# A change to a kernel

A Trainium2 kernel in raw Bass. Each change is traced through the code before it is run; then its result is given, and at the end why.

## The inputs

From the reference program:

~~~python
kernel_name = 'mk_perceiver_d2_seqx_r4_fcc7f2'
~~~

The reference program's inputs, by name, type and shape:

~~~text
x: float32 [32, 64, 256]
ctx_1024: float32 [32, 256, 256]
itok_BxS_0_511: int32 [32, 64]
fside_SxS2_0: float32 [64, 256]
L0_xattn_w_kv_comp: float32 [256, 64]
L0_xattn_w_q_down: float32 [256, 96]
L0_xattn_w_q_up: float32 [96, 1024]
L0_xattn_w_q_rope: float32 [96, 1024]
L0_xattn_w_k_up: float32 [64, 1024]
L0_xattn_w_k_rope: float32 [64, 64]
L0_xattn_w_v_up: float32 [64, 1024]
L0_xattn_w_out: float32 [1024, 256]
L0_attn_W_in: float32 [1024, 256]
L0_attn_conv_w: float32 [512, 4]
L0_attn_conv_b: float32 [512]
L0_attn_W_x: float32 [96, 512]
L0_attn_W_dt: float32 [512, 64]
L0_attn_b_dt: float32 [512]
L0_attn_A_log: float32 [512, 16]
L0_attn_Dp: float32 [512]
L0_attn_W_out: float32 [256, 512]
L0_ffn_gate_w: float32 [64, 256]
L0_ffn_gate_b: float32 [64]
L0_ffn_w1: float32 [64, 176, 256]
L0_ffn_w2: float32 [64, 256, 176]
L0_ffn_w3: float32 [64, 176, 256]
L0_ffn_ws1: float32 [352, 256]
L0_ffn_ws2: float32 [256, 352]
L0_ffn_ws3: float32 [352, 256]
L1_xattn_Wq: float32 [16, 256, 16]
L1_xattn_bq: float32 [16, 16]
L1_xattn_Wk: float32 [16, 256, 16]
L1_xattn_bk: float32 [16, 16]
L1_xattn_Wv: float32 [16, 256, 16]
L1_xattn_bv: float32 [16, 16]
L1_xattn_Wo: float32 [256, 256]
L1_xattn_bo: float32 [256]
L1_attn_Wq: float32 [256, 256]
L1_attn_Wk: float32 [256, 256]
L1_attn_Wv: float32 [256, 256]
L1_attn_Wo: float32 [256, 256]
L1_ffn_w_router: float32 [256, 64]
L1_ffn_b_router: float32 [64]
L1_ffn_we_gate: float32 [64, 256, 128]
L1_ffn_we_up: float32 [64, 256, 128]
L1_ffn_we_down: float32 [64, 128, 256]
L1_ffn_ws_gate: float32 [256, 128]
L1_ffn_ws_up: float32 [256, 128]
L1_ffn_ws_down: float32 [128, 256]
~~~

## The kernel

This version passes the check below. Parts that the changes do not touch are left out, as marked.

~~~python
from contextlib import ExitStack
import numpy as np
import concourse.bass as bass
from concourse import mybir
F32 = mybir.dt.float32
I32 = mybir.dt.int32
U32 = mybir.dt.uint32
BF16 = mybir.dt.bfloat16
ALU = mybir.AluOpType
ACT = mybir.ActivationFunctionType
AX_X = mybir.AxisListType.X
P = 128
B, S, D = 32, 64, 256
SK = 256
T = B * S
NT = T // P
KD = D // P
H = 16
LN_EPS = 1e-5
NEG = -1.0e30
HD, KVC, QC, RD = 64, 64, 96, 64
LOOK = 3
KROWS = B * SK
DI, NST, DTR, KC = 512, 16, 64, 4
NCH = DI // P
GT = 512
NG = T // GT
# ... lines 28 to 33 left out
NB1 = T * K1 // P + E
SLOTS1 = NB1 * P
DROPPED = 1.0e6
HK = 16
class Stage:
    def __init__(self, nc, name):
        self.nc, self.name, self.ctx, self.sems = nc, name, ExitStack(), {}
    def sb(self, name, shape, dt=F32):
        return self.ctx.enter_context(self.nc.sbuf_tensor(f"{self.name}_{name}", shape, dt))
    def ps(self, name, shape):
        return self.ctx.enter_context(self.nc.psum_tensor(f"{self.name}_{name}", shape, F32))
    def sem(self, name, u=0):
        if (name, u) not in self.sems:
            self.sems[name, u] = self.nc.alloc_semaphore(f"{self.name}_{name}{u}")
# ... lines 48 to 64 stand in the diff
            v.bn_stats(self.stats[:, t, :], X[:, t, :]).then_inc(st.sem("bn"), 1)
        v.wait_ge(st.sem("bn"), NT)
        s = self.stats
        v.tensor_tensor(self.tmp[:, 0, :], s[:, :, 1], s[:, :, 4], ALU.add).then_inc(st.sem("ln"), 1)
        v.tensor_tensor(self.tmp[:, 1, :], s[:, :, 1], s[:, :, 4], ALU.subtract).then_inc(st.sem("ln"), 1)
        v.tensor_tensor(self.rstd[:, :], s[:, :, 2], s[:, :, 5], ALU.add).then_inc(st.sem("ln"), 1)
        v.wait_ge(st.sem("ln"), 3)
        v.tensor_scalar(self.mean[:, :], self.tmp[:, 0, :], 0.5, None, ALU.mult).then_inc(st.sem("ln"), 1)
        v.scalar_tensor_tensor(self.tmp[:, 1, :], self.tmp[:, 1, :], 0.25, self.tmp[:, 1, :],
                               ALU.mult, ALU.mult).then_inc(st.sem("ln"), 1)
        v.tensor_scalar(self.rstd[:, :], self.rstd[:, :], 1.0 / D, LN_EPS, ALU.mult, ALU.add).then_inc(st.sem("ln"), 1)
        v.wait_ge(st.sem("ln"), 6)
        v.tensor_tensor(self.tmp[:, 0, :], self.rstd[:, :], self.tmp[:, 1, :], ALU.add).then_inc(st.sem("ln_var"), 1)
        v.wait_ge(st.sem("ln_std"), 1)
        v.reciprocal(self.rstd[:, :], self.tmp[:, 1, :]).then_inc(st.sem("ln_rstd"), 1)
        v.wait_ge(st.sem("ln_rstd"), 1)
    def scalar_std(self, a):
# ... lines 82 to 87 stand in the diff
        v.tensor_scalar(self.xs[:, u, :], X[:, t, :], self.mean[:, bass.ds(t, 1)],
                        self.rstd[:, bass.ds(t, 1)], ALU.subtract, ALU.mult).then_inc(st.sem("xs_ready", u), 1)
    def tensor_tile(self, pe, p, u):
        st = self.st
        pe.wait_ge(st.sem("xs_ready", u), p + 1)
        if self.shared:
            pe.wait_ge(st.sem("xnT_ready", 1 - u), p + u)
        else:
            pe.wait_ge(st.sem("xnT_ready", u), p)
        for k in range(KD):
            mm = pe.transpose(self.banks[u][:, k * P:(k + 1) * P], self.xs[:, u, k * P:(k + 1) * P], self.e["ident"][:, :])
        mm.then_inc(st.sem("xs_free", u), 1)
    def scalar_tile(self, a, p, u, out):
        st = self.st
        a.wait_ge(st.sem("xs_free", u), p + 1)
        carry_waits(a, st.sem("passed_act"))
        a.activation(out, self.banks[u][:, 0:D].rearrange("p (k n) -> p k n", k=KD), ACT.Copy).then_inc(st.sem("xnT_ready", u), 1)
def pipelined(eng, front, back, n=NT // 2):
    front(0, 0)
    with eng.Fori(0, n - 1) as p:
# ... lines 108 to 114 left out
def in_steps(eng, parts, n, R, order=None):
    lag = len(parts) - 1
    assert n > lag // R
    def step(p, j, begun=lag + 1, over=0):
        for i in order or range(lag + 1):
            a = j + lag - i
            if parts[i] and over <= i < begun:
                parts[i](p + a // R, a % R)
    for j in range(-lag, 0):
        step(0, j, begun=lag + j + 1)
    rounds = n - 1 - (lag - 1) // R if lag else n
    with eng.Fori(0, rounds) as p:
# ... lines 127 to 130 left out
def carry_waits(eng, passed):
    eng.sem_inc(passed, 1)
def stage_mla(nc, e, d):
    st = Stage(nc, "a")
    sb, ps, sem = st.sb, st.ps, st.sem
    X, ident = e["X"], e["ident"]
    table = d["key_table"]
    W2 = KVC + RD
    with st.ctx:
        kcompT, krope = sb("kcompT", [KVC, D]), sb("krope", [KVC, RD])
        qup, kup, vup, wout = (sb("qup", [HD, H, QC]), sb("kup", [HD, H, KVC]),
# ... lines 142 to 149 left out
        rows = sb("rows", [P, 2, NT])
# ... lines 151 to 159 left out
        ln = LayerNorm(st, e)
# ... lines 161 to 175 left out
        LOADS = [(kcompT[:, :], d["kcompT"]), (krope[:, :], d["krope"]), (qup[:, :, :], d["qup"]),
# ... lines 177 to 181 left out
        W_ALL = 16 * len(LOADS)
# ... lines 183 to 185 left out
        with nc.Block() as block:
            @block.sync
            def _(sp):
                for dst, src in LOADS:
                    sp.dma_start(dst, src).then_inc(sem("weights"), 16)
                with sp.Fori(0, NT // 2) as p:
                    for u in range(2):
                        sp.wait_ge(sem("keys_done", u), p)
                        sp.dma_start(c[:, u], ctx_v[2 * p + u]).then_inc(sem("ctx", u), 16)
            @block.tensor
            def _(pe):
                pe.wait_ge(sem("weights"), W_ALL)
# ... lines 198 to 224 left out
                def mean(p, u):
# ... lines 226 to 234 left out
            def _(a):
# ... lines 236 to 251 left out
                def mean(p, u):
# ... lines 253 to 272 left out
                v.wait_ge(sem("weights"), W_ALL)
# ... lines 274 to 311 left out
        with nc.Block() as block:
            @block.gpsimd
            def _(g):
# ... lines 315 to 317 left out
                    carry_waits(g, sem("passed_pool"))
# ... lines 319 to 322 left out
                def weighted(p, u):
# ... lines 324 to 334 left out
            def _(pe):
# ... lines 336 to 339 left out
                    pe.wait_ge(sem("xnT_ready", u), p + 1)
# ... lines 341 to 349 left out
                def turn(p, u):
# ... lines 351 to 360 left out
                    pe.wait_ge(sem("x_added"), t)
# ... lines 362 to 366 left out
            def _(a):
# ... lines 368 to 379 left out
                def turned(p, u):
                    a.wait_ge(sem("ol_free", u), p + 1)
                    a.activation(oT[:, u].rearrange("p n c -> p (n c)"), psm[:, :, :].rearrange("p n c -> p (n c)"), ACT.Copy).then_inc(sem("oT"), 1)
                in_steps(a, [front, exps, turned], NT // 2, 2)
            @block.vector
            def _(v):
                def front(p, u):
                    v.wait_ge(sem("kg", u), 48 * p)
                    v.tensor_copy(idxt[:, u, 0:LOOK], idx[:, :, bass.ds(2 * p + u, 1)].rearrange("p j o -> p (j o)")).then_inc(sem("idxt", u), 1)
                    ln.vector_tile(v, p, u)
                def scores(p, u):
# ... lines 391 to 393 left out
                    v.tensor_tensor(kra[:, u, 0], kk, bc(cosq[:, None, :], [P, LOOK, RD]), ALU.mult).then_inc(sem("kra", u), 1)
                    v.tensor_tensor(kra[:, u, 1, :, 0:hf], kk[:, :, hf:RD], bc(sinq[:, None, 0:hf], [P, LOOK, hf]), ALU.mult).then_inc(sem("kra", u), 1)
                    v.tensor_tensor(kra[:, u, 1, :, hf:RD], kk[:, :, 0:hf], bc(sinq[:, None, hf:RD], [P, LOOK, hf]), ALU.mult).then_inc(sem("kra", u), 1)
# ... lines 397 to 401 left out
                    for j in range(LOOK):
                        for h in range(H):
                            ins = v.tensor_tensor_reduce(prod[:, j, h, :], q[:, u, h, :], kg[:, u, j, :], 1.0, 0.0, ALU.mult, ALU.add,
                                                         sc[:, u, h, j:j + 1])
                    ins.then_inc(sem("sdot", u), 1)
                    v.wait_ge(sem("sdot", u), p + 1)
                    s3 = sc[:, u, :, 0:LOOK]
                    v.scalar_tensor_tensor(s3, s3, SCALE, bc(seen[:, bass.ds(t, 1), :], [P, H, LOOK]),
# ... lines 410 to 413 left out
                    v.tensor_tensor(s3, s3, bc(mx[:, u, 0, :, None], [P, H, LOOK]), ALU.subtract).then_inc(sem("shifted", u), 1)
# ... lines 415 to 419 left out
                    v.tensor_tensor(s3, s3, bc(mx[:, u, 2, :, None], [P, H, LOOK]), ALU.mult).then_inc(sem("probs", u), 1)
                def added(p, u):
                    t = 2 * p + u
                    v.wait_ge(sem("y_done"), t + 1)
                    v.tensor_tensor(X[:, bass.ds(t, 1), :].rearrange("p o d -> p (o d)"), X[:, bass.ds(t, 1), :].rearrange("p o d -> p (o d)"),
                                    aux[:, 0:D], ALU.add).then_inc(sem("x_added"), 1)
                in_steps(v, [front, scores, None, added], NT // 2, 2)
def stage_mamba(nc, e, d):
    st = Stage(nc, "b")
    sb, ps, sem = st.sb, st.ps, st.sem
# ... lines 430 to 702 stand in the diff
    X, ident = e["X"], e["ident"]
    capped = layer == 0
    K = K0 if capped else K1
    NB_ = E if capped else NB1
    BW, NBW = (IH, 2) if capped else (F1, 1)
    NSB = SB0 if capped else 1
    slot_tok, xn, y = d[f"slot_tok{layer}"], d[f"xn{layer}"], d[f"y{layer}"]
# ... lines 710 to 712 left out
    with st.ctx:
        xnT = sb("xnT", [P, KD, T])
# ... lines 715 to 719 left out
        with r.ctx:
# ... lines 721 to 724 left out
            ln = LayerNorm(r, e, r.ps("psT2", [P, 512]))
# ... lines 726 to 732 left out
            before = r.sb("before", [P, NT + 1, E])
# ... lines 734 to 744 left out
            sgs, hs = r.sb("sgs", [BW, 2, GT]), r.sb("hs", [BW, NSB, GT])
            psl = r.ps("psl", [P, NT, E])
            psc = r.ps("psc", [P, NT, E])
            pst = r.ps("pst", [P, NT, E])
            pgu = [t[:, :, :].rearrange("p (k t) e -> p k (t e)", k=2) for t in (psl, pst)]
            LOADS = [(gw[:, :, :], d[f"m{layer}_gw"]), (gb[:, :], d[f"m{layer}_gb"].partition_broadcast(P)),
                     (iota[:, :], d["iota_e"].partition_broadcast(P)), (ltri[:, :], d["ltri"]), (ones[:, :], d["ones"]),
                     (base[:, :], d["slot_base"].partition_broadcast(P)), (iotab[:, :], d["iota_b"]), (tokid[:, :], d["tokid"])]
            W_ALL = 16 * len(LOADS)
            with nc.Block() as block:
# ... lines 755 to 814 left out
                def _(a):
                    ln.scalar_std(a)
                    def rows(p, u):
# ... lines 818 to 859 left out
                def _(v):
                    n_step = [0]
                    def step(ins):
                        n_step[0] += 1
                        ins.then_inc(rs("chain"), 1)
                        v.wait_ge(rs("chain"), n_step[0])
# ... lines 866 to 883 left out
                    else:
# ... lines 885 to 888 left out
                        for t in range(NT):
                            for k in range(NGR):
                                ins = v.max(gt8[:, t, k, :], sel[:, t, 8 * k:8 * k + 8])
                        step(ins)
                        step(v.tensor_tensor(gs[:, :, :], gt8[:, :, :, 0], gt8[:, :, :, 1], ALU.add))
                        for t in range(NT):
                            ins = v.max(top[:, t, :], gs[:, t, :])
                        step(ins)
                        for t in range(NT):
                            ins = v.max_index(topi[:, t, :], top[:, t, :], gs[:, t, :])
# ... lines 899 to 907 left out
                    for t in range(NT):
                        ins = v.max(top[:, t, :], sel[:, t, :])
                    step(ins)
                    for t in range(NT):
                        ins = v.max_index(topi[:, t, :], top[:, t, :], sel[:, t, :])
# ... lines 913 to 947 left out
                    for k in range(K):
                        ins = v.tensor_tensor(pr[:, :, k, :], oh[:, :, k, :], sc[:, :, :], ALU.mult)
# ... lines 950 to 962 left out
                    with v.Fori(0, NG) as g:
# ... lines 964 to 970 left out
                            v.tensor_tensor(hs[:, n, :], sgs[:, s, :], pgu[s][0:BW, 1, :], ALU.mult).then_inc(rs("hs", s), 1)
                        for t in range(4):
                            v.wait_ge(rs("out", t % 2), 2 * g + t // 2 + 1)
                            carry_waits(v, rs("passed_dve"))
                            xt = X[:, bass.ds(4 * g + t, 1), :].rearrange("p o d -> p (o d)")
                            v.tensor_tensor(xt, xt, ln.banks[t % 2][:, 0:D], ALU.add).then_inc(rs("x_added", t % 2), 1)
        x = Stage(nc, f"m{layer}x")
        xs = x.sem
        with x.ctx:
# ... lines 980 to 991 left out
            NR = NB_ // R
            def used(p, j):
                return (R // 2) * p + j // 2
            with nc.Block() as block:
                @block.sync
                def _(sp):
                    sp.dma_start(tabi[:, :, :], slot_tok.rearrange("(n r p) o -> r n (p o)", p=P, r=TR)).then_inc(xs("table"), 16)
                    def weights(p, j):
# ... lines 1000 to 1024 left out
                def _(pe):
# ... lines 1026 to 1029 left out
                    def turn(p, j):
# ... lines 1031 to 1056 left out
                def _(a):
                    def rows(p, j):
# ... lines 1059 to 1062 left out
                    def gate(p, j):
# ... lines 1064 to 1075 left out
                def _(v):
# ... lines 1077 to 1081 left out
                    def gated(p, j):
                        u = j % 2
                        v.wait_ge(xs("sg", u), used(p, j) + 1)
                        v.wait_ge(xs("y_done", u), used(p, j))
                        v.tensor_tensor(hT[:, u], sg[:, u], psh[u][0:BW, 1], ALU.mult).then_inc(xs("hT", u), 1)
# ... lines 1087 to 1131 left out
def stage_cross(nc, e, d):
    st = Stage(nc, "x")
    sb, ps, sem = st.sb, st.ps, st.sem
    X, ident = e["X"], e["ident"]
    F2, HP, NR = 2, H // 2, 4
    ISC = float(HK) ** -0.5
    with st.ctx:
# ... lines 1139 to 1142 left out
        xnT, qT = sb("xnT", [P, KD, T]), sb("qT", [P, F2, T])
# ... lines 1144 to 1151 left out
        LOADS = [(wq[:, :, :], d["x_wq"]), (wk[:, :, :], d["x_wk"]), (wv[:, :, :], d["x_wv"]), (wo[:, :, :], d["x_wo"]),
                 (bq[:, :], d["x_bq"]), (bk[:, :], d["x_bk"]), (bv[:, :], d["x_bv"]), (bo[:, :], d["x_bo"]),
                 (one[:, :], d["ones"][0:1, :]), (maskr[0:S, :], d["x_mask"]), (maskr[S:P, :], d["x_mask"]), (bm[:, :], d["pair_mask"])]
        W_ALL = 16 * len(LOADS)
# ... lines 1156 to 1162 left out
                def _(sp):
                    for dst, src in LOADS:
                        sp.dma_start(dst, src).then_inc(qs("weights"), 16)
                    sp.wait_ge(qs("weights"), W_ALL)
# ... lines 1167 to 1193 left out
                def _(v):
                    ln.vector_stats(v)
                    with v.Fori(0, NT // 2) as p:
                        for u in range(2):
                            ln.vector_tile(v, p, u)
# ... lines 1199 to 1214 left out
            def _(sp):
                ctx_v = d["ctxT"].rearrange("(g b) p k n -> g b p k n", b=2)
                with sp.Fori(0, NT) as p:
                    for u in range(2):
                        sp.wait_ge(sem("v_done", u), p)
                        sp.dma_start(c[:, u], ctx_v[bass.ds(p, 1), u].rearrange("o p k n -> (o p) k n")
                                     ).then_inc(sem("ctx", u), 16)
# ... lines 1222 to 1225 left out
                    carry_waits(g, sem("passed_pool"))
# ... lines 1227 to 1237 left out
                def step(p, u, joined, ahead):
                    if ahead:
                        queries(p + 1, u)
                    if u == 0:
                        probs(p, 1)
                    elif ahead:
                        probs(p + 1, 0)
# ... lines 1245 to 1281 left out
                def project(p):
                    pe.wait_ge(sem("taken0"), 2 * p + 2)
                    pe.matmul(psP[1][:, 0:D], one[:, :], bo[:, :], start=True, stop=False)
                    for f in range(F2):
                        mm = pe.matmul(psP[1][:, 0:D], oT[:, f, :], wo[:, f, :], start=False, stop=(f == F2 - 1))
                    mm.then_inc(sem("y_done"), 1)
# ... lines 1288 to 1296 left out
                        pe.wait_ge(sem("x_added"), p)
# ... lines 1298 to 1368 left out
                    carry_waits(v, sem("passed_dve"))
# ... lines 1370 to 1417 left out
                    carry_waits(v, sem("passed_dve"))
                    xt = X[:, bass.ds(p, 1), :].rearrange("p o d -> p (o d)")
                    v.tensor_tensor(xt, xt, psP[1][:, 0:D], ALU.add).then_inc(sem("x_added"), 1)
                schedule(v, start, step, finish)
def stage_self(nc, e, d):
    st = Stage(nc, "s")
    sb, ps, sem = st.sb, st.ps, st.sem
    X, ident = e["X"], e["ident"]
# ... lines 1426 to 1431 left out
        xnT = sb("xnT", [P, KD, T])
# ... lines 1433 to 1449 left out
                def _(sp):
                    for dst, src in LOADS:
                        sp.dma_start(dst, src).then_inc(qs("weights"), 16)
                    sp.wait_ge(qs("weights"), W_ALL)
# ... lines 1454 to 1530 left out
                    carry_waits(g, sem("passed_pool"))
# ... lines 1532 to 1539 left out
                def step(p, u, joined, ahead):
                    g.wait_ge(sem("o_done", u), p)
                    carry_waits(g, sem("passed_pool"))
                    g.tensor_tensor(vb[:, u], bc(vall[:, bass.ds(2 * p + u, 1), :], [P, 2, D]), bc(hm[:, :, None], [P, 2, D]),
                                    ALU.mult).then_inc(sem("v_ready", u), 1)
                    if ahead:
                        queries(p + 1, u)
# ... lines 1547 to 1568 left out
                def project(p, u, last=False):
                    pe.wait_ge(sem("oT"), 2 * p + u + 1)
                    if not last:
                        pe.wait_ge(sem("pT", 1), 2 * p + u + 2)
                    for f in range(F2):
                        mm = pe.matmul(psP[:, 1, 0:D], oT[:, f, :], wo[:, f, :], start=(f == 0), stop=(f == F2 - 1))
                    mm.then_inc(sem("y_done"), 1)
# ... lines 1576 to 1583 left out
                        pe.wait_ge(sem("x_added"), t - 1)
# ... lines 1585 to 1637 left out
                    carry_waits(v, sem("passed_dve"))
# ... lines 1639 to 1675 left out
                    carry_waits(v, sem("passed_dve"))
                    xt = X[:, bass.ds(t, 1), :].rearrange("p o d -> p (o d)")
                    v.tensor_tensor(xt, xt, psP[:, 1, 0:D], ALU.add).then_inc(sem("x_added"), 1)
# ... lines 1679 to 1682 left out
        X = ctx.enter_context(nc.sbuf_tensor("X", [P, NT, D], F32))
        ident = ctx.enter_context(nc.sbuf_tensor("ident", [P, P], F32))
# ... lines 1685 to 1689 left out
            def _(sp):
                sp.dma_start(X[:, :, :], d["x"].rearrange("(t p) d -> p t d", p=P)).then_inc(loaded, 16)
                sp.dma_start(ident[:, :], d["ident"]).then_inc(loaded, 16)
                sp.wait_ge(loaded, 32)
# ... lines 1694 to 1698 left out
            def _(sp):
                sp.dma_start(out.rearrange("(t p) d -> p t d", p=P), X[:, :, :]).then_inc(stored, 16)
                sp.wait_ge(stored, 16)
# ... lines 1702 to 1798 left out
~~~

## The check

Each version is built for the chip and then run in the instruction-level simulator with its race detector on. The run must end, and the outputs must be finite and agree with the reference within bounds. A version can fail by a data race, a semaphore race, a deadlock, NaN or inf, wrong values, a read of memory that it has not written, or a refusal by the build. The simulator fills memory that was never written with NaN and refuses most reads of bytes that still belong to an earlier tile.

## Change 1, to the kernel above

~~~diff
--- before.py
+++ after.py
@@ -48,17 +48,14 @@
         return self.sems[name, u]
 def bc(ap, shape):
     return ap.broadcast_to(shape)
-class LayerNorm:
-    def __init__(self, st, e, other=None):
+class RowStats:
+    def __init__(self, st, e):
         self.st, self.e = st, e
         self.stats = st.sb("stats", [P, NT, 6])
         self.mean = st.sb("mean", [P, NT])
         self.rstd = st.sb("rstd", [P, NT])
         self.tmp = st.sb("lntmp", [P, 2, NT])
-        self.xs = st.sb("xs", [P, 2, D])
-        self.psT = st.ps("psT", [P, 512])
-        self.shared = other is None
-        self.banks = [self.psT, self.psT if other is None else other]
+        self.bias = st.sb("lnbias", [P, NT])
     def vector_stats(self, v):
         st, X = self.st, self.e["X"]
         for t in range(NT):
@@ -82,6 +79,15 @@
         st = self.st
         a.wait_ge(st.sem("ln_var"), 1)
         a.activation(self.tmp[:, 1, :], self.tmp[:, 0, :], ACT.Sqrt).then_inc(st.sem("ln_std"), 1)
+    def vector_bias(self, v):
+        v.scalar_tensor_tensor(self.bias[:, :], self.mean[:, :], -1.0, self.rstd[:, :], ALU.mult, ALU.mult).then_inc(self.st.sem("ln_bias"), 1)
+class LayerNorm(RowStats):
+    def __init__(self, st, e, other=None):
+        RowStats.__init__(self, st, e)
+        self.xs = st.sb("xs", [P, 2, D])
+        self.psT = st.ps("psT", [P, 512])
+        self.shared = other is None
+        self.banks = [self.psT, self.psT if other is None else other]
     def vector_tile(self, v, p, u):
         st, X, t = self.st, self.e["X"], 2 * p + u
         v.wait_ge(st.sem("xs_free", u), p)
@@ -430,273 +436,326 @@
     X, ident = e["X"], e["ident"]
     NB, CQ = GT // S, 2
     NQ = NST // CQ
-    HB, DB = 8, 4
-    PG, PD = NQ * NCH // HB, NQ * NCH // DB
+    NU = NQ * NCH
+    HB, DB = 4, 3
     LP = S + KC - 1
     with st.ctx:
         win = sb("win", [P, KD, 2 * DI])
         convw, convb = sb("convw", [P, NCH, KC]), sb("convb", [P, NCH])
+        cdiag = sb("cdiag", [P, NCH, KC, P])
         wx = sb("wx", [P, NCH, DTR + 2 * NST])
         wdt, bdt = sb("wdt", [DTR, DI]), sb("bdt", [P, NCH])
         A, Dp = sb("A", [P, NCH, NST]), sb("Dp", [P, NCH])
         wout = sb("wout", [P, NCH, D])
-        pso = ps("pso", [P, 512])
-        ln = LayerNorm(st, e, pso)
-        xnT = sb("xnT", [P, KD, T])
+        ln = RowStats(st, e)
+        xs = sb("xs", [P, 2, D])
+        xnT = sb("xnT", [P, KD, GT])
         xcp = sb("xcp", [P, NCH, NB, LP])
-        xz = sb("xz", [P, 2, 2 * NCH, GT])
+        xc = sb("xc", [P, 2, NCH, GT])
+        z = sb("z", [P, NCH, GT])
         th = sb("th", [P, NCH, GT])
-        delta, dx = sb("delta", [P, 2, NCH, GT]), sb("dx", [P, 2, NCH, GT])
+        delta = sb("delta", [P, 2, NCH, GT])
         dbc = sb("dbc", [DTR + 2 * NST, GT])
-        bcb = sb("bcb", [P, 2, 2, CQ, GT])
+        bcb = sb("bcb", [P, 2, NST, GT])
         dA = sb("dA", [P, DB, CQ, GT])
         h = sb("h", [P, HB, CQ, GT])
         yz = sb("yz", [P, NCH, GT])
-        psy = ps("psy", [P, NCH, GT])
+        pdx = ps("pdx", [P, 2, GT])
+        pbx = ps("pbx", [P, CQ, GT])
+        psy = ps("psy", [P, 2, GT])
         psw = ps("psw", [P, 2, GT])
         LOADS = [(win[:, :, :], d["b_win"]), (convw[:, :, :], d["b_convw"]), (convb[:, :], d["b_convb"]),
                  (wx[:, :, :], d["b_wx"]), (wdt[:, :], d["b_wdt"]), (bdt[:, :], d["b_bdt"]),
                  (A[:, :, :], d["b_alog"]), (Dp[:, :], d["b_dp"]), (wout[:, :, :], d["b_wout"])]
         W_ALL = 16 * len(LOADS)
         rows = d["bc_rows"]
-        PER = (7, 6)
-        def buf(t, g):
-            v = t[:, bass.ds(g % 2, 1)]
-            return v.rearrange("p o c n -> p (o c) n")
-        def wait_bank(eng, name, g, r, more):
-            eng.wait_ge(sem(name, r % 2), PER[r % 2] * g + r // 2 + more)
-        NP = 15
-        TENSOR_AT = (8, 9, 10, 12, 12, 12, 13, 13, None, 18, 21, 21, 22, 23, None)
-        SCALAR_AT = (11, 12, 13, 13, 16, 17, 18, 21, 21, 23, 28, 28, 31, 31, 31)
-        VECTOR_AT = (12, 13, 16, 17) + (None,) * 11
-        POOL_AT = (None,) * 14 + (31,)
-        STEPS, FIRST = NQ * NCH, 8
-        TENSOR_TAIL = (None,) * 4 + (33, 33, 36, 37)
-        VECTOR_TAIL = (30, 31, 31, 32, 36, 37, 39, 39)
-        NO_TAIL = (None,) * 8
-        def interleave(eng, piece, step, tail, at, tail_at):
-            def tails(g, i):
-                for r in range(8):
-                    if tail_at[r] == i:
-                        tail(g, r)
-            for r in range(NP):
-                if at[r] is not None:
-                    piece(0, r)
-            for i in range(FIRST):
-                step(0, i)
-            with eng.Fori(0, NG - 1) as g:
-                for i in range(FIRST, STEPS):
-                    step(g, i)
-                    tails(g, i)
-                    for r in range(NP):
-                        if at[r] == i:
-                            piece(g + 1, r)
-                for i in range(FIRST):
-                    step(g + 1, i)
-                    tails(g, STEPS + i)
-            for i in range(FIRST, STEPS):
-                step(NG - 1, i)
-                tails(NG - 1, i)
-            for i in range(FIRST):
-                tails(NG - 1, STEPS + i)
+        PE_AT = {"T": (9, 9, 10, 10), "X": (12, 13, 14, 15), "V": (14, 15, 16, 17), "B": (20,), "D": (22, 22, 23, 23)}
+        ACT_AT = {"N": (8, 8, 9, 9), "T": (10, 10, 11, 11), "X": (13, 14, 15, 16), "V": (15, 16, 17, 18), "S": (19,), "B": (21,),
+                  "D": (23, 23, 24, 24), "L": (25,)}
+        PE_OWN = {"Z": (3, 4, 5, 6)}
+        ACT_OWN = {"Z": (4, 5, 6, 7), "G": (8,)}
+        O_PE, O_DVE, YZ, PDX, POOL_ADD = (4, 5, 6, 7), (6, 7, 8, 9), 2, 3, 27
+        def due(table, i):
+            return [(n, r) for n, at in table.items() for r in range(len(at)) if at[r] == i]
+        turn = {}
+        for n, r in [(n, r) for n in PE_AT for r in range(len(PE_AT[n]))]:
+            turn[n, 0, r] = len(turn)
+        for g in range(NG + 1):
+            for i in range(NU):
+                for n, r in due(PE_OWN, i) if g < NG else ():
+                    turn[n, g, r] = len(turn)
+                for r in range(4):
+                    if O_PE[r] == i and g > 0:
+                        turn["O", g - 1, r] = len(turn)
+                for n, r in due(PE_AT, i) if g < NG - 1 else ():
+                    turn[n, g + 1, r] = len(turn)
+        def bank(name, g, r):
+            return turn[name, g, r] % 2, turn[name, g, r] // 2
+        def pe_takes(pe, name, g, r):
+            s, k = bank(name, g, r)
+            if k:
+                pe.wait_ge(sem("psw_free", s), k)
+            return s
+        def reader_takes(eng, name, g, r):
+            s, k = bank(name, g, r)
+            eng.wait_ge(sem("psw_ready", s), k + 1)
+            return s
+        def taken(eng, name, g, r):
+            s, k = bank(name, g, r)
+            eng.wait_ge(sem("psw_free", s), k + 1)
         with nc.Block() as block:
             @block.sync
             def _(sp):
                 for dst, src in LOADS:
                     sp.dma_start(dst, src).then_inc(sem("weights"), 16)
-                def load(g, nq, first=False):
-                    if nq == 0:
-                        sp.wait_ge(sem("rows_stored"), 16 * (g + 1))
-                    if not first:
-                        last = NCH * (nq - 1) - 1
-                        sp.wait_ge(sem("hc", last % HB), PG * g + last // HB + 1)
-                    for k in range(2):
-                        src = rows[bass.ds(g, 1), k * NST + CQ * nq:k * NST + CQ * nq + CQ, :].rearrange("o n t -> (o n t)")
-                        sp.dma_start(bcb[:, nq % 2, k].rearrange("p n t -> p (n t)"), src.partition_broadcast(P)).then_inc(sem("bcast", nq % 2), 16)
-                load(0, 0, True)
-                load(0, 1, True)
-                with sp.Fori(0, NG - 1) as g:
-                    for nq in range(2, NQ):
-                        load(g, nq)
-                    load(g + 1, 0)
-                    load(g + 1, 1)
-                for nq in range(2, NQ):
-                    load(NG - 1, nq)
+                for g in range(NG):
+                    sp.wait_ge(sem("rows_stored"), 16 * (g + 1))
+                    for nq in range(NQ):
+                        if g:
+                            sp.wait_ge(sem("hc"), NU * g - NQ + nq + 1)
+                        for k in range(2):
+                            src = rows[g:g + 1, k * NST + CQ * nq:k * NST + CQ * nq + CQ, :].rearrange("o n t -> (o n t)")
+                            sp.dma_start(bcb[:, k, CQ * nq:CQ * nq + CQ].rearrange("p n t -> p (n t)"), src.partition_broadcast(P)
+                                         ).then_inc(sem("bcast", nq), 16)
             @block.tensor
             def _(pe):
-                with pe.Fori(0, NT // 2) as p:
-                    for u in range(2):
-                        ln.tensor_tile(pe, p, u)
-                for u in range(2):
-                    pe.wait_ge(sem("xnT_ready", u), NT // 2)
-                pe.wait_ge(sem("weights"), W_ALL)
-                def piece(g, r):
-                    if r < 8:
-                        wait_bank(pe, "psw_free", g, r, 0)
+                def piece(name, g, r):
+                    if name == "T":
+                        pe.wait_ge(sem("xs", r % 2), 2 * g + r // 2 + 1)
+                        s = pe_takes(pe, name, g, r)
                         for k in range(KD):
-                            mm = pe.matmul(psw[:, r % 2, :], win[:, k, r * P:(r + 1) * P], xnT[:, k, bass.ds(GT * g, GT)],
-                                           start=(k == 0), stop=(k == KD - 1))
-                        mm.then_inc(sem("psw_ready", r % 2), 1)
-                    elif r == 9:
+                            mm = pe.transpose(psw[:, s, k * P:(k + 1) * P], xs[:, r % 2, k * P:(k + 1) * P], ident[:, :])
+                    elif name in "XZ":
+                        for t in range(4):
+                            taken(pe, "T", g, t)
+                        pe.wait_ge(sem("weights"), W_ALL)
+                        s, c = pe_takes(pe, name, g, r), r + NCH * (name == "Z")
+                        for k in range(KD):
+                            mm = pe.matmul(psw[:, s, :], win[:, k, c * P:(c + 1) * P], xnT[:, k, :], start=(k == 0), stop=(k == KD - 1))
+                    elif name == "V":
+                        taken(pe, "X", g, r)
+                        pe.wait_ge(sem("pads"), 2)
+                        pe.wait_ge(sem("cdiag"), NCH * KC)
+                        s = pe_takes(pe, name, g, r)
+                        for k in range(KC):
+                            mm = pe.matmul(psw[:, s, :], cdiag[:, r, k, :], xcp[:, r, :, k:k + S], start=(k == 0), stop=(k == KC - 1))
+                    elif name == "B":
                         pe.wait_ge(sem("silu"), g + 1)
-                        wait_bank(pe, "psw_free", g, 8, 0)
+                        s = pe_takes(pe, name, g, r)
                         for c in range(NCH):
-                            mm = pe.matmul(psw[0:DTR + 2 * NST, 0, :], wx[:, c, :], buf(xz, g)[:, c, :], start=(c == 0), stop=(c == NCH - 1))
-                        mm.then_inc(sem("psw_ready", 0), 1)
-                    elif 10 <= r < 14:
-                        c = r - 10
-                        pe.wait_ge(sem("dbc"), g + 1)
-                        wait_bank(pe, "psw_free", g, 9 + c, 0)
-                        pe.matmul(psw[:, (9 + c) % 2, :], wdt[:, c * P:(c + 1) * P], dbc[0:DTR, :], start=True, stop=True
-                                  ).then_inc(sem("psw_ready", (9 + c) % 2), 1)
-                def step(g, i):
-                    s, c, nq = i % HB, i % NCH, i // NCH
-                    if nq == 0:
-                        pe.wait_ge(sem("y", c), g)
-                    pe.wait_ge(sem("hc", s), PG * g + i // HB + 1)
-                    for j in range(CQ):
-                        mm = pe.matmul(psy[:, c, :], ident[:, :], h[:, s, j, :], start=(nq == 0 and j == 0),
-                                       stop=(nq == NQ - 1 and j == CQ - 1))
-                    mm.then_inc(sem("h_free", s), 1)
-                def tail(g, r):
-                    t = r - 4
-                    if t == 0:
-                        pe.wait_ge(sem("yz"), NCH * (g + 1))
-                    out = [pso, ln.psT][t % 2]
-                    pe.wait_ge(sem("x_added", t % 2), 2 * g + t // 2)
-                    for cc in range(NCH):
-                        mm = pe.matmul(out[:, 0:D], yz[:, cc, t * P:(t + 1) * P], wout[:, cc, :], start=(cc == 0), stop=(cc == NCH - 1))
-                    mm.then_inc(sem("out", t % 2), 1)
-                interleave(pe, piece, step, tail, TENSOR_AT, TENSOR_TAIL)
+                            mm = pe.matmul(psw[0:DTR + 2 * NST, s, :], wx[:, c, :], xc[:, g % 2, c, :], start=(c == 0), stop=(c == NCH - 1))
+                    elif name == "D":
+                        taken(pe, "B", g, 0)
+                        s = pe_takes(pe, name, g, r)
+                        mm = pe.matmul(psw[:, s, :], wdt[:, r * P:(r + 1) * P], dbc[0:DTR, :], start=True, stop=True)
+                    mm.then_inc(sem("psw_ready", s), 1)
+                def project(g, t):
+                    pe.wait_ge(sem("yz"), NCH * (g + 1))
+                    s = pe_takes(pe, "O", g, t)
+                    for c in range(NCH):
+                        mm = pe.matmul(psw[:, s, 0:D], yz[:, c, t * P:(t + 1) * P], wout[:, c, :], start=(c == 0), stop=(c == NCH - 1))
+                    mm.then_inc(sem("psw_ready", s), 1)
+                def summed(g, i):
+                    u, c, nq = NU * g + i, i // NQ, i % NQ
+                    k = NCH * g + c
+                    if nq == 0 and k >= 2:
+                        pe.wait_ge(sem("yz"), k - 1)
+                    pe.wait_ge(sem("hs"), u + 1)
+                    mm = pe.matmul(psy[:, k % 2, :], ident[:, :], h[:, u % HB, 0, :], start=(nq == 0), stop=(nq == NQ - 1))
+                    mm.then_inc(sem("h_free"), 1)
+                for n in PE_AT:
+                    for r in range(len(PE_AT[n])):
+                        piece(n, 0, r)
+                for g in range(NG):
+                    for i in range(NU):
+                        for n, r in due(PE_OWN, i):
+                            piece(n, g, r)
+                        for t in range(4):
+                            if O_PE[t] == i and g:
+                                project(g - 1, t)
+                        for n, r in due(PE_AT, i) if g < NG - 1 else ():
+                            piece(n, g + 1, r)
+                        summed(g, i)
+                for t in range(4):
+                    project(NG - 1, t)
             @block.scalar
             def _(a):
                 ln.scalar_std(a)
                 a.wait_ge(sem("weights"), W_ALL)
                 a.activation(A[:, :, :], A[:, :, :], ACT.Exp).then_inc(sem("A_exp"), 1)
-                with a.Fori(0, NT // 2) as p:
-                    for u in range(2):
-                        ln.scalar_tile(a, p, u, xnT[:, :, bass.ds(P * (2 * p + u), P)])
+                a.wait_ge(sem("ln_bias"), 1)
                 a.wait_ge(sem("pads"), 2)
-                def piece(g, r):
-                    if r < 8:
-                        wait_bank(a, "psw_ready", g, r, 1)
-                        if r < NCH:
-                            a.wait_ge(sem("conv", r), g)
-                            out = xcp[:, r, :, KC - 1:LP]
-                        else:
-                            out = buf(xz, g)[:, r, :].rearrange("p (b l) -> p b l", b=NB)
-                        carry_waits(a, sem("passed_act"))
-                        a.activation(out, psw[:, r % 2, :].rearrange("p (b l) -> p b l", b=NB), ACT.Copy).then_inc(sem("psw_free", r % 2), 1)
-                    elif r == 8:
+                def piece(name, g, r):
+                    if name == "N":
+                        t, n = 4 * g + r, 2 * g + r // 2
+                        if n:
+                            s, k = bank("T", (t - 2) // 4, (t - 2) % 4)
+                            a.wait_ge(sem("psw_ready", s), k + 1)
+                        a.activation(xs[:, r % 2, :], X[:, t, :], ACT.Identity, bias=ln.bias[:, t:t + 1], scale=ln.rstd[:, t:t + 1]
+                                     ).then_inc(sem("xs", r % 2), 1)
+                    elif name == "T":
+                        s = reader_takes(a, name, g, r)
+                        if g and r == 0:
+                            zs, zk = bank("Z", g - 1, NCH - 1)
+                            a.wait_ge(sem("psw_ready", zs), zk + 1)
+                        a.activation(xnT[:, :, r * P:(r + 1) * P], psw[:, s, 0:D].rearrange("p (k n) -> p k n", k=KD), ACT.Copy
+                                     ).then_inc(sem("psw_free", s), 1)
+                    elif name == "X":
+                        s = reader_takes(a, name, g, r)
+                        a.activation(xcp[:, r, :, KC - 1:LP], psw[:, s, :].rearrange("p (b l) -> p b l", b=NB), ACT.Copy
+                                     ).then_inc(sem("psw_free", s), 1)
+                    elif name == "V":
+                        s = reader_takes(a, name, g, r)
+                        if g >= 2:
+                            a.wait_ge(sem("yz"), NCH * (g - 1))
+                        a.activation(xc[:, g % 2, r, :], psw[:, s, :], ACT.Identity, bias=convb[:, r:r + 1]).then_inc(sem("psw_free", s), 1)
+                    elif name == "S":
                         for c in range(NCH):
-                            a.wait_ge(sem("conv", c), g + 1)
-                        for c in range(6, 8):
-                            wait_bank(a, "psw_free", g, c, 1)
-                        carry_waits(a, sem("passed_act"))
-                        a.activation(buf(xz, g), buf(xz, g), ACT.Silu).then_inc(sem("silu"), 1)
-                    elif r == 9:
-                        wait_bank(a, "psw_ready", g, 8, 1)
-                        a.wait_ge(sem("rows_stored"), 16 * g)
-                        a.activation(dbc[:, :], psw[0:DTR + 2 * NST, 0, :], ACT.Copy).then_inc(sem("psw_free", 0), 1)
-                        wait_bank(a, "psw_free", g, 8, 1)
-                        a.sem_inc(sem("dbc"), 1)
-                        a.dma_start(rows[bass.ds(g, 1)].rearrange("o n t -> (o n) t"), dbc[DTR:DTR + 2 * NST, :]).then_inc(sem("rows_stored"), 16)
-                    elif 10 <= r < 14:
-                        c = r - 10
-                        wait_bank(a, "psw_ready", g, 9 + c, 1)
-                        if c == 0:
+                            taken(a, "V", g, c)
+                        a.activation(xc[:, g % 2], xc[:, g % 2], ACT.Silu).then_inc(sem("silu"), 1)
+                    elif name == "B":
+                        s = reader_takes(a, name, g, r)
+                        if g:
+                            a.wait_ge(sem("rows_stored"), 16 * g)
+                        a.activation(dbc[:, :], psw[0:DTR + 2 * NST, s, :], ACT.Copy).then_inc(sem("psw_free", s), 1)
+                        taken(a, "B", g, 0)
+                        a.dma_start(rows[g:g + 1].rearrange("o n t -> (o n) t"), dbc[DTR:DTR + 2 * NST, :]).then_inc(sem("rows_stored"), 16)
+                    elif name == "D":
+                        s = reader_takes(a, name, g, r)
+                        if g and r == 0:
                             a.wait_ge(sem("delta"), g)
-                        src = psw[:, (9 + c) % 2, :]
-                        carry_waits(a, sem("passed_act"))
-                        a.activation(buf(delta, g)[:, c, :], src, ACT.Relu, bias=bdt[:, c:c + 1])
-                        a.activation(th[:, c, :], src, ACT.Abs, bias=bdt[:, c:c + 1]).then_inc(sem("psw_free", (9 + c) % 2), 1)
-                    elif r == 14:
-                        a.wait_ge(sem("psw_free", 0), 7 * g + 7)
-                        a.wait_ge(sem("psw_free", 1), 6 * g + 6)
+                        if g >= 2 and r == 0:
+                            a.wait_ge(sem("dx"), NCH * (g - 1))
+                        a.activation(delta[:, g % 2, r, :], psw[:, s, :], ACT.Relu, bias=bdt[:, r:r + 1])
+                        a.activation(th[:, r, :], psw[:, s, :], ACT.Abs, bias=bdt[:, r:r + 1]).then_inc(sem("psw_free", s), 1)
+                    elif name == "L":
+                        for c in range(NCH):
+                            taken(a, "D", g, c)
                         a.activation(th[:, :, :], th[:, :, :], ACT.Exp, scale=-1.0).then_inc(sem("sp_exp"), 1)
                         a.wait_ge(sem("sp_exp"), g + 1)
                         a.activation(th[:, :, :], th[:, :, :], ACT.Ln, bias=1.0).then_inc(sem("sp_ln"), 1)
-                def step(g, i):
-                    s, c, nq = i % DB, i % NCH, i // NCH
+                    elif name == "Z":
+                        s = reader_takes(a, name, g, r)
+                        if g:
+                            a.wait_ge(sem("yz"), NCH * (g - 1) + r + 1)
+                        a.activation(z[:, r, :], psw[:, s, :], ACT.Copy).then_inc(sem("psw_free", s), 1)
+                    elif name == "G":
+                        for c in range(NCH):
+                            taken(a, "Z", g, c)
+                        a.activation(z[:, :, :], z[:, :, :], ACT.Silu).then_inc(sem("gate"), 1)
+                def inputs(k):
+                    a.wait_ge(sem("silu"), k // NCH + 1)
+                    if k >= 2:
+                        a.wait_ge(sem("scan"), NQ * (k - 1))
+                    a.activation(pdx[:, k % 2, :], xc[:, k // NCH % 2, k % NCH, :], ACT.Copy).then_inc(sem("pdx"), 1)
+                def decay(g, i):
+                    u, c, nq = NU * g + i, i // NQ, i % NQ
                     if i == 0:
                         a.wait_ge(sem("delta"), g + 1)
                         a.wait_ge(sem("A_neg"), 1)
-                    a.wait_ge(sem("scan", s), PD * g + i // DB)
-                    carry_waits(a, sem("passed_act"))
-                    dv = buf(delta, g)[:, c, :].rearrange("p (b l) -> p b l", b=NB)[:, :, 1:S]
+                    if u >= DB:
+                        a.wait_ge(sem("scan"), u - DB + 1)
+                    dv = delta[:, g % 2, c, :].rearrange("p (b l) -> p b l", b=NB)[:, :, 1:S]
                     for j in range(CQ):
                         n = CQ * nq + j
-                        ins = a.activation(dA[:, s, j, :].rearrange("p (b l) -> p b l", b=NB)[:, :, 1:S], dv, ACT.Exp,
+                        ins = a.activation(dA[:, u % DB, j, :].rearrange("p (b l) -> p b l", b=NB)[:, :, 1:S], dv, ACT.Exp,
                                            scale=A[:, c, n:n + 1])
-                    ins.then_inc(sem("dA", s), 1)
-                interleave(a, piece, step, None, SCALAR_AT, NO_TAIL)
+                    ins.then_inc(sem("dA"), 1)
+                for n in ACT_AT:
+                    for r in range(len(ACT_AT[n])):
+                        if n == "N" and r >= 2:
+                            continue
+                        piece(n, 0, r)
+                        if n == "T" and r < 2:
+                            piece("N", 0, r + 2)
+                inputs(0)
+                for g in range(NG):
+                    for i in range(NU):
+                        if i % NQ == PDX and NCH * g + i // NQ + 1 < NCH * NG:
+                            inputs(NCH * g + i // NQ + 1)
+                        for n, r in due(ACT_OWN, i):
+                            piece(n, g, r)
+                        for n, r in due(ACT_AT, i) if g < NG - 1 else ():
+                            piece(n, g + 1, r)
+                        decay(g, i)
                 a.wait_ge(sem("rows_stored"), 16 * NG)
             @block.gpsimd
-            def _(g_):
-                g_.memset(dA[:, :, :, :], 0.0).then_inc(sem("pads"), 1)
-                g_.memset(xcp[:, :, :, 0:KC - 1], 0.0).then_inc(sem("pads"), 1)
-                def piece(g, r):
-                    if r == 14:
-                        g_.wait_ge(sem("sp_ln"), g + 1)
-                        carry_waits(g_, sem("passed_pool"))
-                        g_.tensor_tensor(buf(delta, g), buf(delta, g), th[:, :, :], ALU.add).then_inc(sem("delta"), 1)
-                        g_.wait_ge(sem("delta"), g + 1)
-                        carry_waits(g_, sem("passed_pool"))
-                        g_.tensor_tensor(buf(dx, g), buf(delta, g), buf(xz, g)[:, 0:NCH, :], ALU.mult).then_inc(sem("dx"), 1)
-                        g_.wait_ge(sem("dx"), g + 1)
-                def step(g, i):
-                    s, c, nq = i % HB, i % NCH, i // NCH
-                    g_.wait_ge(sem("h_free", s), PG * g + i // HB)
-                    if c == 0:
-                        g_.wait_ge(sem("bcast", nq % 2), 32 * (NQ // 2 * g + nq // 2 + 1))
-                    carry_waits(g_, sem("passed_pool"))
-                    g_.tensor_tensor(h[:, s], bc(buf(dx, g)[:, c:c + 1, :], [P, CQ, GT]), bcb[:, nq % 2, 0], ALU.mult).then_inc(sem("bx", s), 1)
-                interleave(g_, piece, step, None, POOL_AT, NO_TAIL)
+            def _(q):
+                q.memset(dA[:, :, :, :], 0.0).then_inc(sem("pads"), 1)
+                q.memset(xcp[:, :, :, 0:KC - 1], 0.0).then_inc(sem("pads"), 1)
+                def softplus(g):
+                    q.wait_ge(sem("sp_ln"), g + 1)
+                    q.tensor_tensor(delta[:, g % 2], delta[:, g % 2], th[:, :, :], ALU.add).then_inc(sem("delta"), 1)
+                def weighted(g, i):
+                    u, nq = NU * g + i, i % NQ
+                    hs = h[:, u % HB]
+                    q.wait_ge(sem("scan"), u + 1)
+                    if i < NQ:
+                        q.wait_ge(sem("bcast", nq), 32 * (g + 1))
+                    q.tensor_tensor(hs, hs, bcb[:, 1, CQ * nq:CQ * nq + CQ], ALU.mult).then_inc(sem("hc"), 1)
+                    q.wait_ge(sem("hc"), u + 1)
+                    q.tensor_tensor(hs[:, 0, :], hs[:, 0, :], hs[:, 1, :], ALU.add).then_inc(sem("hs"), 1)
+                softplus(0)
+                for g in range(NG):
+                    for i in range(NU):
+                        if i == POOL_ADD and g < NG - 1:
+                            softplus(g + 1)
+                        weighted(g, i)
             @block.vector
             def _(v):
                 ln.vector_stats(v)
-                with v.Fori(0, NT // 2) as p:
-                    for u in range(2):
-                        ln.vector_tile(v, p, u)
+                ln.vector_bias(v)
                 v.wait_ge(sem("weights"), W_ALL)
+                for c in range(NCH):
+                    for k in range(KC):
+                        v.tensor_scalar(cdiag[:, c, k, :], ident[:, :], convw[:, c, k:k + 1], None, ALU.mult).then_inc(sem("cdiag"), 1)
                 v.wait_ge(sem("A_exp"), 1)
                 v.tensor_scalar(A[:, :, :], A[:, :, :], -1.0, None, ALU.mult).then_inc(sem("A_neg"), 1)
                 v.wait_ge(sem("pads"), 2)
-                def piece(g, r):
-                    if r < NCH:
-                        wait_bank(v, "psw_free", g, r, 1)
-                        acc = buf(xz, g)[:, r, :].rearrange("p (b l) -> p b l", b=NB)
-                        v.tensor_scalar(acc, xcp[:, r, :, 0:S], convw[:, r, 0:1], convb[:, r:r + 1], ALU.mult, ALU.add).then_inc(sem("cv", r), 1)
-                        for k in range(1, KC):
-                            v.wait_ge(sem("cv", r), 3 * g + k)
-                            v.scalar_tensor_tensor(acc, xcp[:, r, :, k:k + S], convw[:, r, k:k + 1], acc, ALU.mult, ALU.add
-                                                   ).then_inc(sem("cv" if k < KC - 1 else "conv", r), 1)
-                def step(g, i):
-                    s, q, c, nq = i % HB, i % DB, i % NCH, i // NCH
-                    k = PG * g + i // HB
-                    v.wait_ge(sem("dA", q), PD * g + i // DB + 1)
-                    v.wait_ge(sem("bx", s), k + 1)
-                    hs = h[:, s].rearrange("p j n -> p (j n)")
-                    v.tensor_tensor_scan(hs, dA[:, q].rearrange("p j n -> p (j n)"), hs, 0.0, ALU.mult, ALU.add).then_inc(sem("scan", q), 1)
-                    v.wait_ge(sem("scan", q), PD * g + i // DB + 1)
-                    v.tensor_tensor(h[:, s], h[:, s], bcb[:, nq % 2, 1], ALU.mult).then_inc(sem("hc", s), 1)
-                def tail(g, r):
-                    if r < NCH:
-                        c, i = r, STEPS - NCH + r
-                        v.wait_ge(sem("h_free", i % HB), PG * g + i // HB + 1)
-                        if c < 2:
-                            v.wait_ge(sem("out", c), 2 * g)
-                        v.scalar_tensor_tensor(yz[:, c, :], buf(xz, g)[:, c, :], Dp[:, c:c + 1], psy[:, c, :], ALU.mult, ALU.add).then_inc(sem("y", c), 1)
-                        v.wait_ge(sem("y", c), g + 1)
-                        v.tensor_tensor(yz[:, c, :], yz[:, c, :], buf(xz, g)[:, NCH + c, :], ALU.mult).then_inc(sem("yz"), 1)
-                    else:
-                        t = r - 4
-                        out = [pso, ln.psT][t % 2]
-                        v.wait_ge(sem("out", t % 2), 2 * g + t // 2 + 1)
-                        carry_waits(v, sem("passed_dve"))
-                        xt = X[:, bass.ds(4 * g + t, 1), :].rearrange("p o d -> p (o d)")
-                        v.tensor_tensor(xt, xt, out[:, 0:D], ALU.add).then_inc(sem("x_added", t % 2), 1)
-                interleave(v, piece, step, tail, VECTOR_AT, VECTOR_TAIL)
+                def begin(k):
+                    g, c = k // NCH, k % NCH
+                    v.wait_ge(sem("pdx"), k + 1)
+                    v.wait_ge(sem("delta"), g + 1)
+                    v.tensor_tensor(pdx[:, k % 2, :], delta[:, g % 2, c, :], pdx[:, k % 2, :], ALU.mult).then_inc(sem("dx"), 1)
+                    v.wait_ge(sem("dx"), k + 1)
+                def scanned(g, i):
+                    u, c, nq = NU * g + i, i // NQ, i % NQ
+                    if c == 0:
+                        v.wait_ge(sem("bcast", nq), 32 * (g + 1))
+                    if u:
+                        v.wait_ge(sem("scan"), u)
+                    v.tensor_tensor(pbx[:, :, :], bc(pdx[:, (NCH * g + c) % 2, None, :], [P, CQ, GT]), bcb[:, 0, CQ * nq:CQ * nq + CQ],
+                                    ALU.mult).then_inc(sem("bx"), 1)
+                    v.wait_ge(sem("bx"), u + 1)
+                    v.wait_ge(sem("dA"), u + 1)
+                    if u >= HB:
+                        v.wait_ge(sem("h_free"), u - HB + 1)
+                    v.tensor_tensor_scan(h[:, u % HB].rearrange("p j n -> p (j n)"), dA[:, u % DB].rearrange("p j n -> p (j n)"),
+                                         pbx[:, :, :].rearrange("p j n -> p (j n)"), 0.0, ALU.mult, ALU.add).then_inc(sem("scan"), 1)
+                def gated(k):
+                    g, c = k // NCH, k % NCH
+                    v.wait_ge(sem("h_free"), NQ * (k + 1))
+                    v.wait_ge(sem("gate"), g + 1)
+                    v.scalar_tensor_tensor(psy[:, k % 2, :], xc[:, g % 2, c, :], Dp[:, c:c + 1], psy[:, k % 2, :], ALU.mult, ALU.add
+                                           ).then_inc(sem("y"), 1)
+                    v.wait_ge(sem("y"), k + 1)
+                    v.tensor_tensor(yz[:, c, :], z[:, c, :], psy[:, k % 2, :], ALU.mult).then_inc(sem("yz"), 1)
+                def added(g, t):
+                    s = reader_takes(v, "O", g, t)
+                    v.tensor_tensor(X[:, 4 * g + t, :], X[:, 4 * g + t, :], psw[:, s, 0:D], ALU.add).then_inc(sem("psw_free", s), 1)
+                for g in range(NG):
+                    for i in range(NU):
+                        if i % NQ == 0:
+                            begin(NCH * g + i // NQ)
+                        if i % NQ == YZ and NCH * g + i // NQ:
+                            gated(NCH * g + i // NQ - 1)
+                        for t in range(4):
+                            if O_DVE[t] == i and g:
+                                added(g - 1, t)
+                        scanned(g, i)
+                gated(NCH * NG - 1)
+                for t in range(4):
+                    added(NG - 1, t)
 def stage_moe(nc, e, d, layer):
     st = Stage(nc, f"m{layer}")
     sb, ps, sem = st.sb, st.ps, st.sem
~~~

### Trace

1. Hunks in order.
- `LayerNorm` is split into `RowStats` plus subclass, and `bias` (64 bytes) is added.
- `vector_bias` writes it and increments `ln_bias`.
- `stage_mamba` gets new buffers `cdiag`, `xs`, `xc`, `z`, `pdx`, `pbx`. `bcb` now holds all 16 states; `xnT`, `dA` and `h` shrink; `psy` has 2 banks and `psw` 2.
- The `Fori` schedule becomes an unrolled one with `turn` numbering for `psw`.
- Sync, tensor, scalar, Pool and vector streams are rewritten, with semaphores `hc`, `hs`, `scan`, `dA`, `bx`, `h_free` as single counters.

2. SBUF space, in bytes per partition:
- X and ident 16896; win 8192; convw and convb 80; cdiag 8192; wx 1536; wdt and bdt 2064; A and Dp 272; wout 4096. Running total 41328.
- Stats group 704; xs 2048; xnT 4096; xcp 4·8·67·4 = 8576; xc 16384; z 8192; th 8192; delta 16384; dbc 2048. Total 107952.
- bcb 2·16·512·4 = 65536; dA 12288; h 16384; yz 8192. Total 210352.

The Trainium skill's page on SBUF gives about 208 KiB usable. That leaves about 2,400 bytes, if lines 1685-1689 allocate nothing large.

3. PSUM: pdx, pbx, psy and psw take 2 banks each, 8 in all. Before the change, pso 1, psT 1, psy 4 and psw 2 were also 8. It fits exactly.

4. Operand legality. Vector instructions: `begin` reads delta and pdx (PSUM); `bx` reads pdx (PSUM) and bcb; the scan reads dA and pbx (PSUM); `gated` reads xc and psy, then z and psy; `added` reads X and psw. Each has at most one PSUM tensor input, the limit in the Trainium skill's PSUM page, and every PSUM write is fp32. Pool touches only h, bcb, delta and th. The conv matmul has moving `xcp[:, r, :, k:k+S]`, 8×64 = 512 columns into one bank.

5. `RowStats`. `vector_stats` ends with a wait on `ln_rstd`, so mean and rstd are complete before `vector_bias`. It gives (−mean)·rstd. ACT waits `ln_bias` 1, and x·rstd + bias is the normalised row. The subclass keeps xs, psT and banks for other stages.

6. `turn` against PE issue order. Prologue: T 0-3, X 4-7, V 8-11, B 12, D 13-16. Group 0: Z 17-20, then T(1) 21-24, X0 25, X1 26, at i=14 X2 27 and V0 28, at i=15 X3 29 and V1 30, V2 31, V3 32, B 33, D 34-37. Group 1: Z0 38, Z1 39, O0 40, Z2 41, O1 42, Z3 43, O2 44, O3 45, T 46. The PE loop emits own pieces, then projections, then `PE_AT`, the same order. The tail's four projections match g = NG in the numbering.

7. Is `psw_free`, incremented by both ACT and DVE, a semaphore race? PE waits `psw_free[s] >= k` before turn 2k+s, so one turn per slot is outstanding. Increment k+1 follows PE's write, which follows increment k. One increment can meet each wait, and each bank has one owner at a time.

8. Deadlock around O, group 1. PE at i=5 wants turn 42, needing 40 freed by DVE at i=6. DVE gets there after unit 5, needing dA 5 and `h_free` for local unit 1. ACT at i=5 needs Z1 (39), issued at PE i=4. At i=6 Z3 (43) needs Z2 read by ACT at i=6, and Z2 was issued before O1. O2 (44) needs 42, freed at DVE i=7; O3 (45) needs 43, freed at ACT i=7. T0 and T1 (46, 47) need O2 and O3, freed at DVE i=8 and i=9, before `scanned(9)`. ACT's N2 and N3 at i=9 wait on T0 and T1, but dA 8 is already issued. No cycle.

9. The remaining pieces: PE at i needs only frees done by ACT at index ≤ i. For example V0 (28) needs X1 (26), freed at ACT i=14; D2 (36) needs D0, freed at ACT i=23. ACT reads follow one index later, and PE's stalls come before `summed(i)` while ACT needs only `scan` of u−3. In the prologue N2 follows T0's read and waits T0's ready. L at 25, softplus at 27 and `inputs` at 26 (silu at 19) precede group g+1.

10. h and dA rings. Scan u=4 waits `h_free` 1, unit 0's consumption; u=127 waits 124, unit 123. `decay` u=3 waits scan 1; u=127 waits 125, unit 124. Pool multiplies after scan u+1, waits `hc`, adds the halves, then `hs`; PE sums half 0. dA's first column of every sequence stays zero from the memset: `[:, :, 1:S]` skips it, and both writer and scanner wait `pads`.

11. pdx and pbx. ACT writes pdx[k%2] after scan ≥ 8(k−1), so chunk k−2's last `bx` is over. DVE multiplies in place after `pdx` k+1 and waits `dx`. pbx is rewritten only after `scan` u. ACT and DVE are in different pdx banks.

12. psy. PE opens chunk k after `yz` k−1, which is `gated(k-2)`. `gated(k)` waits `h_free` 8(k+1), the close of the group on that bank. It runs at unit 8(k+1)+2, and PE's units up to 8(k+1)−1 need no later DVE work.

13. bcb. The reload for g waits `hc` 32g−8+nq+1: g=1, nq=0 gives 25, unit 24, the last chunk's state pair 0. DVE's read of half 0 precedes `scan`, hence `hc`. Each `bcast[nq]` gets 32 per group and is waited in full. This heeds the DMA page of the Trainium skill: only the full count means landed.

14. Other reuse.
- xc for g≥2 waits `yz` 4(g−1).
- z[r] waits `yz` 4(g−1)+r+1.
- delta waits `dx` 4(g−1), and th waits `delta` g.
- yz[0] of group g is written at i=10, after `added` at i=9 saw O3 ready.
- dbc waits `rows_stored` 16g, and ACT has already seen D(g−1) ready.
- xnT waits Z3 of g−1; xcp[r] is rewritten after ACT saw V(g−1, r) ready; xs waits on T of t−2.
- X rows read by N(g+1) are disjoint from rows updated for g−1.

15. Values. cdiag is diag of tap k, so four accumulating matmuls give the causal convolution with pads at columns 0-2. `convb` enters as bias before Silu. The gate uses win columns 512 upward. PE waits `cdiag` 16. Removed `carry_waits` mostly stood before instructions with register-held addresses; the new stream is static and waits directly.

16. Weighing: no ordering gap or cycle was found. The thin place is space, about 2,400 bytes spare, with some allocation lines unseen. The riskiest new access is the shared `psw` pair, closed by `pe.wait_ge(sem("psw_free", s), k)`. The forecast is a pass.

Verdict before the run: it passes the check (chance of passing: 83 in 100).

### Result

The version passed the check. It also gave the right result on a Trainium2 chip.

## Why change 1 passed

A near version failed with a data race:

~~~text
RaceCondition: Single-core race (core 0)
WRITE(b_pbx) without proper synchronization with prior op READ(b_pbx) which is DVE instruction #1894, but this WRITE is only synchronized with DVE instructions through #1893.
Prior Instruction I-3750 : DVE TensorScalarPtr wait:S[b_dA0]>=1 out=[dt.float32@b_h_set:[[4096, 128], [1, 1024]]] in=[dt.float32@b_dA_set:[[3072, 128], [1, 1024]], 0, dt.float32@b_pbx_set:[[1024, 128], [1, 1024]]] op0=AluOpType.mult reverse0=False op1=AluOpType.add reverse1=False apply_transpose=False is_tensor_scalar_addr=False is_scalar_tensor_tensor=True is_tensor_tensor_scan=True negate_second_output=False  update:S[b_scan0]++1
[cut]
~~~

From that version to this one (the hunks that bear on the fault; 9 others are left out):

~~~diff
--- before.py
+++ after.py
@@ -725,4 +723,6 @@
                     if c == 0:
                         v.wait_ge(sem("bcast", nq), 32 * (g + 1))
+                    if u:
+                        v.wait_ge(sem("scan"), u)
                     v.tensor_tensor(pbx[:, :, :], bc(pdx[:, (NCH * g + c) % 2, None, :], [P, CQ, GT]), bcb[:, 0, CQ * nq:CQ * nq + CQ],
                                     ALU.mult).then_inc(sem("bx"), 1)
~~~

The place most easily broken is `pbx`. It is one buffer of CQ rows, not a ring, and `scanned` rewrites it for every unit, 128 times in all. The previous reader is the preceding `tensor_tensor_scan` on the same vector queue. In most units the existing waits do not cover that read: the last `bx` wait ahead of the overwrite proves vector work only through the preceding multiply, which was issued before that scan, and the `dA` and `h_free` waits stand before the scan.

`if u:` / `v.wait_ge(sem("scan"), u)` closes it. The preceding scans have raised `scan` to exactly u, so the wait proves that scan u-1 has finished reading `pbx`.

The near version lacked those two lines. Its message names a WRITE of `b_pbx` against a READ by vector instruction #1894, with synchronisation only through #1893. The printed prior instruction waits `b_dA0` >= 1 and increments `b_scan0`, so it is the scan of unit 0. The writer is not named and is likely unit 1's multiply; #1893 is likely unit 0's multiply, known through `bx`.

The deciding rule is the checker's, from the message: a same-engine overwrite on this vector queue needs a wait or an explicit drain that covers the earlier reader. The Trainium skill measures stale same-engine reads after writes and does not report this write-after-read case. The near version on a chip: not run. The final version passed the simulator and was right on the chip.

The trace in hindsight. The forecast was right. Step 11 decided it: "pbx is rewritten only after `scan` u", though step 16 called the `psw` pair riskiest.

Step 4, "Pool touches only h, bcb, delta and th", is false: Pool also runs `q.memset(dA[:, :, :, :], 0.0)` and a memset of `xcp`, both in SBUF.

Step 9, "ACT needs only `scan` of u−3", is false: ACT also waits on `yz`, `dx`, `delta` and `silu`. Its "`inputs` at 26" is false too: with PDX = 3 the last `inputs` call of a group stands at i=27, which still precedes group g+1.

Step 2's total recounts to 210352 bytes, about 2,400 below the usable space, but rested on left-out allocation lines; the pass settles that the build fits. It also settles, for the checker, the cycle doubts of steps 8 and 9 and the `psw_free` question of step 7.

To carry over. When a change puts a single-buffered intermediate between two instructions of one vector queue, check that a wait or an explicit drain ahead of the next overwrite covers its last reader, not only its last writer.
